# Weight-splitting work shared out again among the Scalar, GpSimd and Vector engines: an output-projection unit and the last block-boundary unit

A Trainium2 kernel in raw Bass, reviewed for correctness before it was run.

## The reference

~~~python
import numpy as np
import jax
import jax.numpy as jnp
def _softmax(x, axis=-1):
    return jax.nn.softmax(x, axis=axis)
def _gelu(x):
    return jax.nn.gelu(x, approximate=True)
def _silu(x):
    return jax.nn.silu(x)
def _sigmoid(x):
    return jax.nn.sigmoid(x)
def _layernorm(x, axis=-1, eps=1e-05):
    m = jnp.mean(x, axis=axis, keepdims=True)
    v = jnp.var(x, axis=axis, keepdims=True)
    return (x - m) / jnp.sqrt(v + eps)
def _scatter_add(tgt, idx, src, axis=0):
    return tgt.at[idx].add(src)
def _segment_sum(src, seg, n):
    return jax.ops.segment_sum(src, seg, n)
kernel_name = 'mk_flamingo_gated_d1_seqx_r4_e3b45e'
def setup_inputs(seed: int=0):
    np.random.seed(seed)
    _w = jnp.asarray
    def _rec_inputs():
        import jax
        import jax.numpy as jnp
        _rk = jax.random.key(seed)
        x = -0.0005207 + 1.001 * jax.random.normal(jax.random.fold_in(_rk, 1), (8, 256, 1024), jnp.float32)
        _lenS = 256 - jax.random.randint(jax.random.fold_in(_rk, 7), (8,), 0, max(1, 256 // 4) + 1, jnp.int32)
        _lenS2 = 256 - jax.random.randint(jax.random.fold_in(_rk, 8), (8,), 0, max(1, 256 // 4) + 1, jnp.int32)
        _ctx_4096P = jax.random.normal(jax.random.fold_in(_rk, 11), (8, 16, 1024), jnp.float32)
        _ctx_4096c = jax.random.dirichlet(jax.random.fold_in(_rk, 511), 0.3 * jnp.ones((16,), jnp.float32), (8, 256))
        _ctx_4096t = jnp.einsum('bsk,bkd->bsd', _ctx_4096c, _ctx_4096P)
        _ctx_4096t = _ctx_4096t * jax.lax.rsqrt(jnp.mean(jnp.square(_ctx_4096t)) + 1e-12) * 0.953939
        ctx_4096 = -0.00010331 + 0.999899 * (_ctx_4096t + 0.3 * jax.random.normal(jax.random.fold_in(_rk, 611), (8, 256, 1024), jnp.float32))
        _g = jax.random.normal(jax.random.fold_in(_rk, 9001), (2, 1), jnp.float32)
        _g = jnp.sign(_g) * jnp.maximum(jnp.abs(_g), 1.0) + (_g == 0) * 1.0
        g_xattn = _g[0]
        g_ffn = _g[1]
        return (x, ctx_4096, g_xattn, g_ffn)
    x, ctx_4096, g_xattn, g_ffn = _rec_inputs()
    def _L0_xattn_setup():
        import jax, jax.numpy as jnp
        import numpy as np
        B, Q, D = (8, 64, 1024)
        CTX = 1024
        H, KV, HD = (16, 4, 96)
        G = H // KV
        key = jax.random.key(seed)
        ks = jax.random.split(key, 6)
        s = 0.02
        return {'latents': jax.random.normal(ks[0], (B, Q, D), jnp.float32), 'context': jax.random.normal(ks[1], (B, CTX, D), jnp.float32), 'Wq': jax.random.normal(ks[2], (H * HD, D), jnp.float32) * s, 'Wk': jax.random.normal(ks[3], (KV * HD, D), jnp.float32) * s, 'Wv': jax.random.normal(ks[4], (KV * HD, D), jnp.float32) * s, 'Wo': jax.random.normal(ks[5], (D, H * HD), jnp.float32) * s}
    _L0_xattn_all = _L0_xattn_setup()
    _L0_xattn_in = {k: v for k, v in _L0_xattn_all.items() if k in ('Wq', 'Wk', 'Wv', 'Wo')}
    del _L0_xattn_all
    def _L0_ffn_setup():
        import jax, jax.numpy as jnp
        import numpy as np
        HID, INT, LAT, NE, K = (1024, 2048, 512, 8, 2)
        LN_EPS = 1e-05
        def _layernorm(x, gamma, beta):
            mu = jnp.mean(x, axis=-1, keepdims=True)
            var = jnp.var(x, axis=-1, keepdims=True)
            return (x - mu) * jax.lax.rsqrt(var + LN_EPS) * gamma + beta
        key = jax.random.key(seed)
        ks = jax.random.split(key, 8)
        s = lambda d: 1.0 / np.sqrt(d)
        return {'hidden_states': jax.random.normal(ks[0], (4, 512, HID), jnp.float32), 'gate_w': jax.random.normal(ks[1], (HID, NE), jnp.float32) * s(HID), 'up_w': jax.random.normal(ks[2], (HID, INT), jnp.float32) * s(HID), 'down_w': jax.random.normal(ks[3], (INT, HID), jnp.float32) * s(INT), 'fc1_w': jax.random.normal(ks[4], (HID, LAT), jnp.float32) * s(HID), 'fc2_w': jax.random.normal(ks[5], (LAT, HID), jnp.float32) * s(LAT), 'expert_w': jax.random.normal(ks[6], (LAT, LAT), jnp.float32), 'ln_gamma': jnp.ones((HID,), jnp.float32), 'ln_beta': jnp.zeros((HID,), jnp.float32)}
    _L0_ffn_all = _L0_ffn_setup()
    _L0_ffn_in = {k: v for k, v in _L0_ffn_all.items() if k in ('gate_w', 'up_w', 'down_w', 'fc1_w', 'fc2_w', 'expert_w', 'ln_gamma', 'ln_beta')}
    del _L0_ffn_all
    return {'x': x, 'ctx_4096': ctx_4096, 'g_xattn': g_xattn, 'g_ffn': g_ffn, 'L0_xattn_Wq': _L0_xattn_in['Wq'], 'L0_xattn_Wk': _L0_xattn_in['Wk'], 'L0_xattn_Wv': _L0_xattn_in['Wv'], 'L0_xattn_Wo': _L0_xattn_in['Wo'], 'L0_ffn_gate_w': _L0_ffn_in['gate_w'], 'L0_ffn_up_w': _L0_ffn_in['up_w'], 'L0_ffn_down_w': _L0_ffn_in['down_w'], 'L0_ffn_fc1_w': _L0_ffn_in['fc1_w'], 'L0_ffn_fc2_w': _L0_ffn_in['fc2_w'], 'L0_ffn_expert_w': _L0_ffn_in['expert_w'], 'L0_ffn_ln_gamma': _L0_ffn_in['ln_gamma'], 'L0_ffn_ln_beta': _L0_ffn_in['ln_beta']}
def reference(x, ctx_4096, g_xattn, g_ffn, L0_xattn_Wq, L0_xattn_Wk, L0_xattn_Wv, L0_xattn_Wo, L0_ffn_gate_w, L0_ffn_up_w, L0_ffn_down_w, L0_ffn_fc1_w, L0_ffn_fc2_w, L0_ffn_expert_w, L0_ffn_ln_gamma, L0_ffn_ln_beta):
    import jax
    import jax.numpy as jnp
    def _L0_xattn_ref(latents, context, Wq, Wk, Wv, Wo):
        import jax, jax.numpy as jnp
        import numpy as np
        B, Q, D = (8, 64, 1024)
        CTX = 1024
        H, KV, HD = (16, 4, 96)
        G = H // KV
        b, q_len, _ = latents.shape
        hidden = jnp.concatenate([context, latents], axis=1)
        s_len = hidden.shape[1]
        q = (latents @ Wq.T).reshape(b, q_len, H, HD)
        k = (hidden @ Wk.T).reshape(b, s_len, KV, HD)
        v = (hidden @ Wv.T).reshape(b, s_len, KV, HD)
        q = q.transpose(0, 2, 1, 3).reshape(b, KV, G, q_len, HD)
        k = k.transpose(0, 2, 1, 3)
        v = v.transpose(0, 2, 1, 3)
        scale = 1.0 / jnp.sqrt(jnp.asarray(HD, q.dtype))
        scores = jnp.einsum('bkgqd,bksd->bkgqs', q, k) * scale
        attn = jax.nn.softmax(scores.astype(jnp.float32), axis=-1).astype(q.dtype)
        out = jnp.einsum('bkgqs,bksd->bkgqd', attn, v)
        out = out.reshape(b, H, q_len, HD).transpose(0, 2, 1, 3).reshape(b, q_len, H * HD)
        return out @ Wo.T
    def _L0_ffn_ref(hidden_states, gate_w, up_w, down_w, fc1_w, fc2_w, expert_w, ln_gamma, ln_beta):
        import jax, jax.numpy as jnp
        import numpy as np
        HID, INT, LAT, NE, K = (1024, 2048, 512, 8, 2)
        LN_EPS = 1e-05
        def _layernorm(x, gamma, beta):
            mu = jnp.mean(x, axis=-1, keepdims=True)
            var = jnp.var(x, axis=-1, keepdims=True)
            return (x - mu) * jax.lax.rsqrt(var + LN_EPS) * gamma + beta
        logits = jnp.einsum('bsh,he->bse', hidden_states, gate_w)
        routing_weights, selected_experts = jax.lax.top_k(logits, K)
        h = jax.nn.relu(jnp.einsum('bsh,hi->bsi', hidden_states, up_w)) ** 2
        shared_out = jnp.einsum('bsi,ih->bsh', h, down_w)
        x_latent = jnp.einsum('bsh,hl->bsl', hidden_states, fc1_w)
        expert_out = jnp.einsum('bsl,lm->bsm', x_latent, expert_w)
        moe_out = expert_out * jnp.sum(routing_weights, axis=-1, keepdims=True)
        routed_out = jnp.einsum('bsl,lh->bsh', moe_out, fc2_w)
        return _layernorm(shared_out + routed_out, ln_gamma, ln_beta)
    x = x + jnp.tanh(g_xattn[0]) * _L0_xattn_ref(_layernorm(x, axis=-1), ctx_4096, L0_xattn_Wq, L0_xattn_Wk, L0_xattn_Wv, L0_xattn_Wo)
    x = x + jnp.tanh(g_ffn[0]) * _L0_ffn_ref(_layernorm(x, axis=-1), L0_ffn_gate_w, L0_ffn_up_w, L0_ffn_down_w, L0_ffn_fc1_w, L0_ffn_fc2_w, L0_ffn_expert_w, L0_ffn_ln_gamma, L0_ffn_ln_beta)
    return x
_drawn_inputs = setup_inputs
def setup_inputs(seed=0):
    import zlib
    import numpy as np
    out = dict(_drawn_inputs(seed))
    spreads = {'L0_ffn_ln_gamma': (1.0, 0.2), 'L0_ffn_ln_beta': (0.0, 0.1)}
    factors = {'L0_xattn_Wq': 2.762, 'L0_xattn_Wk': 2.723}
    for name, (base, spread) in spreads.items():
        noise = np.random.default_rng([zlib.crc32(name.encode()), seed]).standard_normal(out[name].shape)
        drawn = base * np.exp(spread * noise) if base else spread * noise
        out[name] = jnp.asarray(drawn.astype(out[name].dtype))
    for name, factor in factors.items():
        out[name] = (out[name] * factor).astype(out[name].dtype)
    return out
~~~

## The kernel before

This version passed the check below.

Parts that the change does not touch are left out, as marked.

~~~python
from contextlib import ExitStack
import concourse.bass as bass
from concourse import mybir
from concourse.alu_op_type import AluOpType as ALU
F32 = mybir.dt.float32
F32R = mybir.dt.float32r
ACT = mybir.ActivationFunctionType
AX = mybir.AxisListType
BATCH, SEQ, DIM = 8, 256, 1024
KV, GROUP, HD = 4, 4, 96
INT, LAT, EXPERTS = 2048, 512, 8
EPS = 1e-5
SCALE = float(HD) ** -0.5
P = 128
TOK = 512
BLOCKS = BATCH * SEQ // TOK
BPB = TOK // SEQ
TT = TOK // P
KC = DIM // P
HT = 3
OT = KV * HT
UT = INT // P
LT = LAT // P
HALF = DIM // 2
KVW = HT * P + KV * HD
GPAD = 66
DC = (LT + UT) // 2
MXW = TT * GROUP + P - GROUP
U_CTX = 0
U_Q00 = U_CTX + KC
U_X = U_Q00 + 1
U_Q = U_X + KC - 1
U_O = U_Q + KV * HT
U_FC1 = U_O + 2 * (OT // 2)
U_UP0 = U_FC1 + LT
U_EXP = U_UP0 + 2
U_UP2 = U_EXP + LT // 2
U_DOWN = U_UP2 + UT - 2
UNITS = U_DOWN + 2 * DC
assert UNITS % 2 == 0
UNIT_UP = [U_UP0, U_UP0 + 1] + [U_UP2 + j for j in range(UT - 2)]
EARLY = 4
PRING = 6
NBANK = 8
def steps_main():
    s = [("kv", 0, kc) for kc in range(KC)] + [("q", 0, 0)] + [("kv", 1, kc) for kc in range(KC)]
    s += [("q", 0, 1), ("max", 0, 0), ("max", 0, 1), ("q", 0, 2), ("max", 0, 2), ("max", 0, 3), ("q", 1, 0),
          ("maxT", 0), ("q", 1, 1)]
    for g in range(KV):
        n = g + 1
        if g == 0:
            order = [("max", n, 0), ("score", g, 0), ("q", n, 2), ("max", n, 1), ("score", g, 1), ("pv", g, 0),
                     ("max", n, 2), ("score", g, 2), ("pv", g, 1)]
        elif n < KV:
            order = [("max", n, 0), ("score", g, 0), ("q", n, 1), ("pv", g, 0), ("max", n, 1), ("score", g, 1),
                     ("q", n, 2), ("max", n, 2), ("score", g, 2), ("pv", g, 1)]
        else:
            order = [("score", g, 0), ("score", g, 1), ("pv", g, 0), ("score", g, 2), ("pv", g, 1)]
        order += [("max", n, 3), ("score", g, 3), ("pv", g, 2), ("q", n + 1, 0), ("maxT", n), ("pv", g, 3)]
        s += [x for x in order if x[1] < KV]
    s += [("o", h, c) for h in range(2) for c in range(OT // 2)]
    a = s.index(("pv", KV - 1, 3))
    s[a], s[a + 1] = s[a + 1], s[a]
    s += [("ln2T", kc) for kc in range(KC)]
    s += [("gate",), ("fc1", 0), ("fc1", 1), ("gateT",), ("fc1", 2), ("rbc",), ("fc1", 3), ("up", 0), ("up", 1)]
    s += [("exp", j) for j in range(LT)] + [("up", j) for j in range(2, UT)]
    for c in range(DC):
        s += [("down", 0, c)]
        if 2 <= c < KC + 2:
            s += [("ln1T", c - 2)]
    s += [("down", 1, c) for c in range(DC)]
    return s
STEPS = steps_main()
def riders():
    r = {("q", 0, 2): [(h, tt, 4 * h + tt) for h in (0, 1) for tt in range(TT)],
         ("q", 1, 0): [(2, tt, 1 + tt) for tt in range(TT)] + [(3, tt, 4 + tt) for tt in range(TT)]}
    r = {s: [(("max", 0, h, tt), at) for h, tt, at in v] for s, v in r.items()}
    r["q", 1, 1] = [(("maxT", 0), 2)]
    for g in range(KV - 1):
        for n in range(4):
            r["score", g, n] = [(("max", g + 1, n, tt), min(tt + 1, 3)) for tt in range(TT)]
    return r
RIDERS = riders()
def bank_plan():
    jobs = []
    for s in STEPS:
# ... lines 87 to 138 left out
LO_DVE = [k for k in range(KV * 16) if k in (1, 3, 5, 7) or k - (KV - 1) * 16 in (3, 7, 15)]
LO_POOL = [k for k in range(KV * 16 + LT + UT) if k not in LO_DVE]
VECTOR_STEPS = vector_steps()
BANK, FILLS = bank_plan()
MEAN_LINKS = 4
AHEAD_LINKS = 2 + 2 * (1 + MEAN_LINKS)
DVE_LINKS = 2 * KV * 4 + 4 * (1 + MEAN_LINKS) + TT + 2 + 3
FILLS_AHEAD = [1] * NBANK
# ... lines 147 to 154 left out
def unit_of(s):
# ... lines 156 to 161 left out
    if s[0] == "fc1":
        return U_FC1 + s[1]
    if s[0] == "exp" and s[1] % 2 == 0:
        return U_EXP + s[1] // 2
# ... lines 166 to 185 left out
def split_plan():
    plan = {}
    for k, s in enumerate(STEPS):
# ... lines 189 to 191 left out
        if s[0] == "q":
            follows = next(x for x in STEPS[k + 1:] if x[0] not in ("max", "maxT"))
            s = follows if follows[0] == "score" else s
        plan.setdefault(s, []).append(u + 2)
    return plan
SPLITS = split_plan()
ENDS = unit_ends()
COUNTED = [u for u in range(UNITS) if u not in ENDS]
# ... lines 200 to 204 left out
def layer_kernel(nc, x, ctxT, g_x, g_f, w_kv, w_q, w_o, w_fc1, w_exp, w_up, w_down, w_gate, gamma, beta, out):
    ctx = ExitStack()
    with ctx:
        sem = lambda name: ctx.enter_context(nc.semaphore(name))
# ... lines 209 to 262 left out
        moe_lo = place("moe_lo", [P, LT, TOK], F32R, r_qb + 2 * K4)
        w_st = place("w_st", [P, 2, DIM], F32, r_ws)
        w_hi = place("w_hi", [P, 2, DIM], F32R, r_wh)
        w_lo = place("w_lo", [P, 2, DIM], F32R, r_wl)
        ident = place("ident", [P, P], F32, region(4 * P))
        gate_w = place("gate_w", [P, KC, GPAD], F32R, region(4 * KC * GPAD))
# ... lines 269 to 288 left out
        bank = [ctx.enter_context(nc.psum_tensor(f"bank{b}", [P, TOK], F32)) for b in range(NBANK)]
        full = [sem(f"bank_full{b}") for b in range(NBANK)]
        read = [sem(f"bank_read{b}") for b in range(NBANK)]
        w_loaded = [Count(sem(f"w_loaded{s}"), UNITS // 2, step=16) for s in range(2)]
        w_hi_done = Count(sem("w_hi_done"), UNITS)
        w_ready = Count(sem("w_ready"), UNITS)
        w_used = Count(sem("w_used"), len(COUNTED))
        c_loaded = [Count(sem(f"c_loaded{s}"), KC // 2, step=16) for s in range(2)]
# ... lines 297 to 341 left out
        def unit_dram(u):
# ... lines 343 to 346 left out
            if u < U_O:
                return w_q[u - U_Q], DIM
            if u < U_FC1:
                return w_o[u - U_O], DIM
            if u < U_UP0:
                return w_fc1[u - U_FC1], DIM
            if U_EXP <= u < U_UP2:
                return w_exp[u - U_EXP], DIM
# ... lines 355 to 366 left out
        def late_tiles(c):
            return range(2 * c + 2, min(2 * c + 4, OT)) if c else ()
        def may_split(u, last):
            return u < UNITS or not last
        @block.sync
        def _(sp):
            def load_unit(i, u, ahead=None):
                src, n = unit_dram(u)
                if ahead is None:
                    sp.wait_ge(w_ready.sem, w_ready.at(i, u + 1 - 2))
                sp.dma_start(w_st[:, u % 2, 0:n], src).then_inc(w_loaded[u % 2].sem, 16)
            def load_ctx(i, kc):
                if kc >= 2:
# ... lines 380 to 395 left out
            HEAD = KC
# ... lines 397 to 399 left out
            def store(i, tt):
                sp.wait_ge(y_ready.sem, y_ready.at(i, tt + 1))
                waited(sp)
                sp.dma_start(out_rows[i, tt], y[:, tt, :]).then_inc(out_stored.sem, 16)
            def body(i, last):
                for u in range(HEAD, UNITS):
                    load_unit(i, u)
                    if U_O + 2 <= u < U_O + 2 + TT:
# ... lines 408 to 411 left out
                        sp.dma_start(x2[:, tt, :], x_rows[i, tt]).then_inc(xres_loaded[tt].sem, 16)
                    if u == U_FC1 - 2:
                        sp.wait_ge(o_ready.sem, o_ready.at(i, OT - EARLY))
                        sp.dma_start(gam[:, :], gamma.partition_broadcast(P)).then_inc(gb_loaded.sem, 16)
                        sp.dma_start(bet[:, :], beta.partition_broadcast(P)).then_inc(gb_loaded.sem, 16)
                    if u == U_DOWN - 4 and not last:
                        b, v = fill(i, ("exp", LT - 1))
                        sp.wait_ge(read[b], v + 1)
                        waited(sp)
                        load_rows(i + 1)
                if not last:
                    unit_used(sp, i, UNITS - 4)
                    waited(sp)
                    for u in range(HEAD):
# ... lines 426 to 435 left out
        def _(act):
            copy = lambda o, i_: nc.scalar.activation(o, i_, ACT.Copy)
            def split_w(i, u, ahead=None):
                n = unit_dram(u % UNITS)[1]
                if ahead is None:
                    unit_used(act, i, u - 2)
                i, u = (i, u) if u < UNITS else (i + 1, u - UNITS)
                act.wait_ge(w_loaded[u % 2].sem, w_loaded[u % 2].at(i, u // 2 + 1))
                copy(w_hi[:, u % 2, 0:n], w_st[:, u % 2, 0:n]).then_inc(w_hi_done.sem, 1)
            def split_c(i, kc):
                act.wait_ge(c_loaded[kc % 2].sem, c_loaded[kc % 2].at(i, kc // 2 + 1))
# ... lines 447 to 473 left out
            for n in range(2):
                split_c(0, n)
                split_w(0, n, ahead=True)
            for kc in range(KC):
                b = when_full("ahead", ("ln1T", kc))
                copy(x_hi[:, kc, :], bank[b][:, :]).then_inc(x1_hi.sem, 1)
            def body(i, last):
                for s in STEPS:
# ... lines 482 to 523 left out
                        n = s[1] * 4 + s[2]
                        if n >= 2:
                            b, v = fill(i, ("pv", (n - 2) // 4, (n - 2) % 4))
                            act.wait_ge(read[b], v + 1)
                        b = when_full(i, s)
                        slot = inv_guess[32 * (n % 2):32 * (n % 2) + 32]
                        nc.scalar.activation(slot, bank[b][96:128, :].rearrange("p (h s) -> p h s", h=2),
                                             ACT.Ln).then_inc(ln_done.sem, 1)
                        act.wait_ge(ln_done.sem, ln_done.at(i, n + 1))
                        nc.scalar.activation(slot, slot, ACT.Exp, scale=-1.0).then_inc(inv_ready.sem, 1)
                        if s[1:] == (KV - 2, 2):
                            for t in range(EARLY):
                                copy(o_part(True, t), o32[:, t, :]).then_inc(o_hi_done.sem, 1)
                    elif kind == "ln2T":
                        b = when_full(i, s)
                        copy(x_hi[:, s[1], :], bank[b][:, :]).then_inc(x2_hi.sem, 1)
                    elif kind == "ln1T" and not last:
                        b = when_full(i, s)
                        copy(x_hi[:, s[1], :], bank[b][:, :]).then_inc(x1_hi.sem, 1)
                    elif kind == "gate":
                        b = when_full(i, s)
                        copy(gate_log[0:GPAD, :], bank[b][0:GPAD, :]).then_inc(read[b], 1)
                    elif kind == "rbc":
                        b = when_full(i, s)
                        copy(r_bc[:, :], bank[b][:, :]).then_inc(read[b], 1)
                    elif kind == "fc1":
                        b = when_full(i, s)
                        copy(lat_hi[:, s[1], :], bank[b][:, :]).then_inc(lat_hi_done.sem, 1)
                    elif kind in ("exp", "up"):
                        n = t32_order(s)
                        b = when_full(i, s)
                        if kind == "up":
                            lo_done(act, i, KV * 16 + n - 2)
                            nc.scalar.activation(t32[:, n % 2, :], bank[b][:, :], ACT.Relu).then_inc(relu_done.sem, 1)
                        if kind == "up" and may_split(u + 2, last):
                            split_w(i, u + 2)
                        b, v = fill(i, s)
                        act.wait_ge(read[b], v + 1)
                        dst = moe_hi[:, s[1], :] if kind == "exp" else h_hi[:, s[1], :]
                        copy(dst, t32[:, n % 2, :]).then_inc(t_hi_done.sem, 1)
                    elif kind == "down" and s[2] == DC - 1:
                        for tt in range(TT):
                            b = when_full(i, ("down", s[1], tt))
                            copy(y[:, tt, s[1] * HALF:(s[1] + 1) * HALF], bank[b][:, :]).then_inc(read[b], 1)
                            if s[1] == 1 and last:
                                guess_rstd(i, 3 + tt, slice(tt, tt + 1))
                    if kind == "o" and s[1:] == (1, OT // 2 - 2):
                        guess_rstd(i, 1, slice(0, 2))
                        act.wait_ge(ln2_scales.sem, ln2_scales.at(i, 1))
                        act.wait_ge(o_ready.sem, o_ready.at(i, OT - EARLY))
                        for tt in range(2):
                            layernorm2(tt)
                    if kind == "o" and s[1:] == (1, OT // 2 - 1):
                        guess_rstd(i, 2, slice(2, 4))
                        act.wait_ge(ln2_scales.sem, ln2_scales.at(i, 2))
                        layernorm2(2)
                    for v in SPLITS.get(s, ()):
                        if may_split(v, last):
                            split_w(i, v)
                    if kind == "kv" and s[1] == 0 and s[2] + 2 < KC:
                        split_c(i, s[2] + 2)
                    if kind == "down" and s[1] == 1 and s[2] >= DC - 2 and not last:
                        split_c(i + 1, s[2] - (DC - 2))
                    if kind == "down" and s[1:] == (0, 1) and not last:
                        guess_rstd(i, 3)
                    if kind == "down" and s[1:] == (1, DC - 1) and not last:
                        guess_rstd(i, 4)
            over_blocks(act, body)
        @block.gpsimd
        def _(pool):
            def lo(out_, x32, hi):
                return nc.gpsimd.tensor_tensor(out_, x32, hi.bitcast(F32), ALU.subtract)
            def split_w(i, u):
                i, u = (i, u) if u < UNITS else (i + 1, u - UNITS)
                n = unit_dram(u)[1]
                pool.wait_ge(w_hi_done.sem, w_hi_done.at(i, u + 1))
                lo(w_lo[:, u % 2, 0:n], w_st[:, u % 2, 0:n], w_hi[:, u % 2, 0:n]).then_inc(w_ready.sem, 1)
            def split_c(i, kc):
                pool.wait_ge(c_hi_done.sem, c_hi_done.at(i, kc + 1))
                lo(c_lo[:, kc % 2, :], c_st[:, kc % 2, :], c_hi[:, kc % 2, :]).then_inc(c_ready.sem, 1)
            pool.sem_inc(out_stored.sem, out_stored.credit)
            for b in range(NBANK):
                pool.sem_inc(read[b], 1)
            nc.gpsimd.memset(ident[:, :], 0.0).then_inc(zeroed, 1)
            nc.gpsimd.memset(gate_w[:, :, :].bitcast(F32), 0.0).then_inc(zeroed, 1)
            pool.wait_ge(zeroed, 2)
            nc.gpsimd.affine_select(out=ident[:, :], in_=ident[:, :], compare_op=ALU.not_equal, fill=1.0, base=0,
                                    pattern=[[-1, P]], channel_multiplier=1).then_inc(ident_ready, 1)
            pool.wait_ge(gate_hi_done, 1)
            lo(gate_w[:, :, 32:32 + EXPERTS], gate_st[:, :, :], gate_w[:, :, 0:EXPERTS]).then_inc(gate_ready, 1)
            for n in range(2):
                split_c(0, n)
                split_w(0, n)
            def body(i, last):
                for s in STEPS:
                    kind, u = s[0], unit_of(s)
                    if kind == "up" and may_split(u + 2, last):
                        split_w(i, u + 2)
                    if kind == "kv" and s[1:] == (0, KC - 1):
                        b, v = fill(i, ("kv", 0, 0))
                        pool.wait_ge(full[b], v)
                        waited(pool)
                        nc.gpsimd.memset(v_hi[:, :, :, :, HD:P].rearrange("p c t g d -> p (c t g) d").bitcast(F32),
                                         1.0).then_inc(ones_ready.sem, 1)
                    elif kind == "score":
                        for kt in range(4):
                            k = s[1] * 16 + s[2] * 4 + kt
                            if k in LO_DVE:
                                continue
                            b, v = fill(i, s + (kt,))
                            pool.wait_ge(read[b], v + 1)
                            lo(p_lo[:, k % PRING].rearrange("p b s -> p (b s)"), t32[:, k % 2, :],
                               p_hi[:, k % PRING].rearrange("p b s -> p (b s)")).then_inc(lo_ready.sem, 1)
                    elif s == ("pv", KV - 2, 2):
                        for t in range(EARLY):
                            pool.wait_ge(o_hi_done.sem, o_hi_done.at(i, t + 1))
                            lo(o_part(False, t), o32[:, t, :], o_part(True, t)).then_inc(oe_ready.sem, 1)
                    elif kind == "gate":
                        b, v = fill(i, ("ln2T", KC - 1))
# ... lines 643 to 645 left out
                    elif kind in ("exp", "up"):
                        n = t32_order(s)
                        pool.wait_ge(t_hi_done.sem, t_hi_done.at(i, n + 1))
                        hi, dst = (moe_hi, moe_lo) if kind == "exp" else (h_hi, h_lo)
                        lo(dst[:, s[1], :], t32[:, n % 2, :], hi[:, s[1], :]).then_inc(lo_ready.sem, 1)
                    for v in SPLITS.get(s, ()):
                        if may_split(v, last):
                            split_w(i, v)
                    if kind == "kv" and s[1] == 0 and s[2] + 2 < KC:
                        split_c(i, s[2] + 2)
                    if kind == "down" and s[1] == 1 and s[2] >= DC - 2 and not last:
                        split_c(i + 1, s[2] - (DC - 2))
            over_blocks(pool, body)
        @block.vector
        def _(dve):
            v_ = nc.vector
            links = [0]
            def link(i, op):
                links[0] += 1
                op.then_inc(dve_chain.sem, 1)
                dve.wait_ge(dve_chain.sem, AHEAD_LINKS + dve_chain.at(i, links[0]) if i is not None else links[0])
            def when_full(i, job):
                b, v = fill(i, job)
                dve.wait_ge(full[b], v)
                return b
            def stats(src, tt, h):
                return v_.bn_stats(bn[:, tt, h, :], src[:, tt, h * HALF:(h + 1) * HALF])
            def variance(i, tiles):
                waited(dve)
                for tt in tiles:
                    op = v_.bn_aggr(mv[:, tt, :], bn[:, tt, :, :].rearrange("p a b -> p (a b)"))
# ... lines 677 to 679 left out
            def refine(i, ki, k, tiles):
                t = slice(tiles[0], tiles[-1] + 1)
                dve.wait_ge(rstd_guess.sem, rstd_guess.at(ki, k))
                link(i, v_.tensor_tensor(newt[:, t], rstd0[:, t], rstd0[:, t], ALU.mult))
                link(i, v_.scalar_tensor_tensor(newt[:, t], newt[:, t], -0.5, var[:, t], ALU.mult, ALU.mult))
# ... lines 685 to 688 left out
            def layernorm(dst, src, tt):
                return v_.tensor_scalar(dst[:, tt, :], src[:, tt, :], mv[:, tt, 0:1], rstd[:, tt:tt + 1],
                                        ALU.subtract, ALU.mult)
            def lo(out_, x32, hi):
                return v_.tensor_tensor(out_, x32, hi.bitcast(F32), ALU.subtract)
            def finish(i, tt):
# ... lines 695 to 698 left out
            link(None, v_.memset(row_max[:, :], 0.0))
            dve.wait_ge(ident_ready, 1)
            link(None, v_.tensor_scalar(neg_mask[:, :], ident[0:GROUP, 0:GROUP], -1.0, None, ALU.mult))
            for tt in range(TT):
                dve.wait_ge(x_loaded[tt].sem, 16)
                stats(rows, tt, 0)
                op = stats(rows, tt, 1)
# ... lines 706 to 711 left out
            for kc in range(KC):
                b = when_full("ahead", ("ln1T", kc))
                dve.wait_ge(x1_hi.sem, kc + 1)
                lo(x_lo[:, kc, :], bank[b][:, :], x_hi[:, kc, :]).then_inc(read[b], 1)
            dve.wait_ge(tanh_ready, 1)
            assert links[0] == AHEAD_LINKS, links[0]
            def body(i, last):
                links[0] = 0
                for s in VECTOR_STEPS:
                    kind = s[0]
                    if kind == "kv" and s[2] == KC - 1:
# ... lines 723 to 726 left out
                        for t in range(HT):
                            b = when_full(i, ("kv", src, t))
                            dve.wait_ge(kv_hi.sem, kv_hi.at(i, src * (HT + TT) + t + 1))
                            lo(k_lo[0:96, t, :, src, :], bank[b][0:96, :].rearrange("p (b s) -> p b s", b=BPB),
                               k_hi[0:96, t, :, src, :])
                            lo(k_lo[32 * t:32 * t + 32, 3, :, src, :],
                               bank[b][96:128, :].rearrange("p (b s) -> p b s", b=BPB),
                               k_hi[32 * t:32 * t + 32, 3, :, src, :]).then_inc(read[b], 1)
                        for tt in range(TT):
                            b = when_full(i, ("kv", src, HT + tt))
                            dve.wait_ge(kv_hi.sem, kv_hi.at(i, src * (HT + TT) + HT + tt + 1))
                            lo(v_lo[:, src, tt, :, :], bank[b][:, 0:KV * HD].rearrange("p (g d) -> p g d", g=KV),
                               v_hi[:, src, tt, :, 0:HD]).then_inc(read[b], 1)
                    elif kind == "q":
                        g, t = s[1:]
                        b = when_full(i, s)
                        dve.wait_ge(q_hi_done.sem, q_hi_done.at(i, g * HT + t + 1))
                        lo(q_lo[g % 2][0:96, t, :], bank[b][0:96, :], q_hi[g % 2][0:96, t, :])
                        lo(q_lo[g % 2][32 * t:32 * t + 32, 3, :], bank[b][96:128, :],
                           q_hi[g % 2][32 * t:32 * t + 32, 3, :]).then_inc(read[b], 1)
                    elif kind == "max":
                        g, h = s[1:]
                        if h == 0 and g:
                            b, v = fill(i, ("maxT", g - 1))
                            dve.wait_ge(full[b], v)
                        for tt in range(TT):
                            b = when_full(i, s + (tt,))
# ... lines 754 to 762 left out
                    elif kind == "pv":
# ... lines 764 to 766 left out
                        acc = bank[b][:, :].rearrange("p (h s) -> p h s", h=2)
                        dve.wait_ge(inv_ready.sem, inv_ready.at(i, g * 4 + n + 1))
                        r = slice(32 * (n % 2), 32 * (n % 2) + 32)
                        guess, inv = inv_guess[r], neg_inv[r]
# ... lines 771 to 773 left out
                        for j in range(HT):
                            r = slice(32 * j, 32 * j + 32)
                            if pair == 0:
                                op = v_.scalar_tensor_tensor(o_t[r, 0:2, bt, :], acc[r], -1.0, inv,
                                                             ALU.mult, ALU.mult)
                            else:
                                v_.scalar_tensor_tensor(o_t[r, 2, bt, :], acc[r, 0, :], -1.0, inv[:, 0, :],
                                                        ALU.mult, ALU.mult)
                                op = v_.scalar_tensor_tensor(o_t[96:128, j, bt, :], acc[r, 1, :], -1.0,
                                                             inv[:, 1, :], ALU.mult, ALU.mult)
                        op.then_inc(read[b], 1)
                    elif kind == "score":
                        for kt in range(4):
                            k = s[1] * 16 + s[2] * 4 + kt
                            if k in LO_DVE:
                                b, v = fill(i, s + (kt,))
                                dve.wait_ge(read[b], v + 1)
                                lo(p_lo[:, k % PRING].rearrange("p b s -> p (b s)"), t32[:, k % 2, :],
                                   p_hi[:, k % PRING].rearrange("p b s -> p (b s)")).then_inc(lo_ready_dve.sem, 1)
                    elif kind == "o" and s[1] == 0 and s[2] < OT // 2 - 1:
                        for t in late_tiles(s[2]):
                            dve.wait_ge(o_hi_done.sem, o_hi_done.at(i, t + 1))
                            lo(o_part(False, t), o32[:, t, :], o_part(True, t)).then_inc(o_ready.sem, 1)
                    elif kind == "o" and s[2] == OT // 2 - 1:
                        half = s[1]
                        for tt in range(TT):
                            b = when_full(i, ("o", half, tt))
                            xs = x2[:, tt, half * HALF:(half + 1) * HALF]
                            if half == 0:
                                dve.wait_ge(xres_loaded[tt].sem, xres_loaded[tt].at(i, 1))
                            op = v_.scalar_tensor_tensor(xs, bank[b][:, :], tg[:, 0:1], xs, ALU.mult, ALU.add)
                            op.then_inc(read[b], 1)
                            b, v = fill(i, ("o", half, tt))
                            dve.wait_ge(read[b], v + 1)
                            op = stats(x2, tt, half)
                            if half == 1 and tt % 2:
                                link(i, op)
                                variance(i, [tt - 1, tt])
                                refine(i, i, 1 + tt // 2, [tt - 1, tt])
                                t = slice(tt - 1, tt + 1)
                                v_.scalar_tensor_tensor(nmr[:, t], mv[:, t, 0], -1.0, rstd[:, t], ALU.mult,
                                                        ALU.mult).then_inc(ln2_scales.sem, 1)
                        if half == 1:
                            layernorm(rows, x2, TT - 1).then_inc(xn2_last.sem, 1)
                    elif kind == "ln2T":
                        b = when_full(i, s)
                        dve.wait_ge(x2_hi.sem, x2_hi.at(i, s[1] + 1))
                        lo(x_lo[:, s[1], :], bank[b][:, :], x_hi[:, s[1], :]).then_inc(read[b], 1)
                    elif kind == "gateT":
                        b = when_full(i, s)
                        t4 = bank[b][:, :].rearrange("p (t e) -> p t e", t=TT)
                        link(i, v_.tensor_copy(logits[:, :, :], t4[:, :, 0:EXPERTS]))
                        v_.tensor_tensor(logits[:, :, :], logits[:, :, :], t4[:, :, 32:32 + EXPERTS],
                                         ALU.add).then_inc(read[b], 1)
                        b, v = fill(i, s)
                        dve.wait_ge(read[b], v + 1)
                        waited(dve)
                        for tt in range(TT):
                            op = v_.max(top8[:, tt, :], logits[:, tt, :])
                        link(i, op)
                        link(i, v_.tensor_tensor(r_sum[:, :], top8[:, :, 0], top8[:, :, 1], ALU.add))
                        for tt in range(TT):
                            op = v_.tensor_scalar(r_diag[:, tt * P:(tt + 1) * P], ident[:, :], r_sum[:, tt:tt + 1],
                                                  None, ALU.mult)
                        op.then_inc(diag_ready.sem, 1)
                    elif kind == "fc1":
                        b = when_full(i, s)
                        dve.wait_ge(lat_hi_done.sem, lat_hi_done.at(i, s[1] + 1))
                        lo(lat_lo[:, s[1], :], bank[b][:, :], lat_hi[:, s[1], :]).then_inc(read[b], 1)
                    elif kind == "exp":
                        n = t32_order(s)
                        b, v = fill(i, ("rbc",))
                        dve.wait_ge(read[b], v + 1)
                        b = when_full(i, s)
                        lo_done(dve, i, KV * 16 + n - 2)
                        v_.tensor_tensor(t32[:, n % 2, :], bank[b][:, :], r_bc[:, :], ALU.mult).then_inc(read[b], 1)
                    elif kind == "up":
                        n = t32_order(s)
                        b = when_full(i, s)
                        dve.wait_ge(relu_done.sem, relu_done.at(i, s[1] + 1))
                        v_.scalar_tensor_tensor(t32[:, n % 2, :], bank[b][:, :], 0.0, t32[:, n % 2, :],
                                                ALU.max, ALU.mult).then_inc(read[b], 1)
                    elif kind == "down" and s[1:] == (0, 0) and not last:
                        for tt in range(TT):
                            dve.wait_ge(x_loaded[tt].sem, x_loaded[tt].at(i + 1, 1))
                            stats(rows, tt, 0)
                            op = stats(rows, tt, 1)
                        link(i, op)
                        mean_var(i, i, 3)
                        for tt in range(TT):
                            layernorm(rows, rows, tt).then_inc(xn_ready.sem, 1)
                    elif kind == "ln1T" and not last:
                        b = when_full(i, s)
                        dve.wait_ge(x1_hi.sem, x1_hi.at(i + 1, s[1] + 1))
                        lo(x_lo[:, s[1], :], bank[b][:, :], x_hi[:, s[1], :]).then_inc(read[b], 1)
                    elif kind == "down" and s[2] == DC - 1:
                        for tt in range(TT):
                            b, v = fill(i, ("down", s[1], tt))
                            dve.wait_ge(read[b], v + 1)
                            op = stats(y, tt, s[1])
                            if s[1] == 1 and last:
                                link(i, op)
                                variance(i, [tt])
                                for t in range(max(tt - 1, 0), tt + (tt == TT - 1)):
                                    refine(i, i, 3 + t, [t])
                                    finish(i, t)
                        if s[1] == 1 and not last:
                            link(i, op)
                            mean_var(i, i, 4)
                            for tt in range(TT):
                                finish(i, tt)
                    if kind == "down" and s[1:] == (0, 2):
                        dve.wait_ge(gb_loaded.sem, gb_loaded.at(i, 2))
                        v_.tensor_scalar(bet[:, :], bet[:, :], tg[:, 1:2], None, ALU.mult)
                        link(i, v_.tensor_scalar(gam[:, :], gam[:, :], tg[:, 1:2], None, ALU.mult))
                    elif kind == "down" and s[1] == 0 and 3 <= s[2] < 3 + TT:
                        tt = s[2] - 3
                        op = v_.tensor_tensor(x2[:, tt, :], x2[:, tt, :], bet[:, :], ALU.add)
                        if tt == TT - 1:
                            link(i, op)
                assert last or links[0] == DVE_LINKS, links[0]
            over_blocks(dve, body)
        @block.tensor
        def _(pe):
# ... lines 898 to 949 left out
            def body(i, last):
                for s in STEPS:
# ... lines 952 to 954 left out
                    units = {"o": OT // 2, "down": DC}.get(kind)
                    joined = units and s[1] == 1 and s[2] >= units - 2 and (kind == "o" or last)
                    if joined and s[2] == units - 2 or s == ("fc1", 0):
                        continue
                    if kind == "gate":
                        u = U_FC1
                    if u is not None:
                        if not joined:
                            pe.wait_ge(w_ready.sem, w_ready.at(i, u + 1))
                        wh, wl = w_hi[:, u % 2, :], w_lo[:, u % 2, :]
                    op = None
                    if kind == "kv":
# ... lines 967 to 1011 left out
                    elif kind == "score":
# ... lines 1013 to 1018 left out
                        A = HD + GROUP
# ... lines 1020 to 1043 left out
                    elif kind in ("o", "down"):
# ... lines 1045 to 1047 left out
                        for t in range(2 * (c - joined), 2 * c + 2):
                            v = u - c + t // 2
                            w = slice(t % 2 * HALF, (t % 2 + 1) * HALF)
                            wh, wl = w_hi[:, v % 2, w], w_lo[:, v % 2, w]
                            if kind == "o":
                                parts.append((t, o_part(True, t), o_part(False, t), wh, wl))
# ... lines 1054 to 1068 left out
                        for tt, some in order:
                            job, tok = (kind, half, tt), slice(tt * P, (tt + 1) * P)
                            b = when_free(i, job) if c == 0 else fill(i, job)[0]
                            if joined and tt == 0:
                                pe.wait_ge(w_ready.sem, w_ready.at(i, u + (some is p1)))
                            for t, ah, al, wh, wl in some:
                                op = split_product(bank[b][:, :], ah[:, tok], al[:, tok], wh, wl,
# ... lines 1076 to 1080 left out
                    elif kind == "ln2T":
                        for tt in range(TT if s[1] == 0 else 0):
# ... lines 1083 to 1086 left out
                            for kc in range(KC):
                                transpose_tile(i, ("ln2T", kc), tt)
                    elif kind == "ln1T" and not last:
                        if s[1] == 0:
                            pe.wait_ge(xn_ready.sem, xn_ready.at(i + 1, TT))
# ... lines 1092 to 1127 left out
def kernel(x, ctx_4096, g_xattn, g_ffn, L0_xattn_Wq, L0_xattn_Wk, L0_xattn_Wv, L0_xattn_Wo, L0_ffn_gate_w,
# ... lines 1129 to 1159 left out
    args = [nc.dram_tensor(k, a.shape, F32, kind="ExternalInput").ap() for k, a in arrays.items()]
    args.append(nc.dram_tensor("out", (BATCH * SEQ, DIM), F32, kind="ExternalOutput").ap())
# ... lines 1162 to 1165 left out
~~~

## The change

The change takes weight-splitting work off busy places in the schedule. The low half of the last output-projection unit, `U_LO_DVE = U_FC1 - 1`, is now computed on the Vector engine, which has spare time during the second half of the projection, so GpSimd skips it and can go on to the fc1 units. At a block's end the Scalar engine splits the high half of the next block's unit 1 between its last two copies of the down-projection result, so the next block's first weights are ready sooner.

~~~diff
--- before.py
+++ after.py
@@ -38,8 +38,9 @@
 U_DOWN = U_UP2 + UT - 2
 UNITS = U_DOWN + 2 * DC
 assert UNITS % 2 == 0
 UNIT_UP = [U_UP0, U_UP0 + 1] + [U_UP2 + j for j in range(UT - 2)]
+U_LO_DVE = U_FC1 - 1
 EARLY = 4
 PRING = 6
 NBANK = 8
 def steps_main():
@@ -564,8 +565,10 @@
                     elif kind == "down" and s[2] == DC - 1:
                         for tt in range(TT):
                             b = when_full(i, ("down", s[1], tt))
                             copy(y[:, tt, s[1] * HALF:(s[1] + 1) * HALF], bank[b][:, :]).then_inc(read[b], 1)
+                            if s[1] == 1 and not last and tt == TT - 2:
+                                split_w(i, u + 2)
                             if s[1] == 1 and last:
                                 guess_rstd(i, 3 + tt, slice(tt, tt + 1))
                     if kind == "o" and s[1:] == (1, OT // 2 - 2):
                         guess_rstd(i, 1, slice(0, 2))
@@ -577,9 +580,9 @@
                         guess_rstd(i, 2, slice(2, 4))
                         act.wait_ge(ln2_scales.sem, ln2_scales.at(i, 2))
                         layernorm2(2)
                     for v in SPLITS.get(s, ()):
-                        if may_split(v, last):
+                        if may_split(v, last) and v != UNITS + 1:
                             split_w(i, v)
                     if kind == "kv" and s[1] == 0 and s[2] + 2 < KC:
                         split_c(i, s[2] + 2)
                     if kind == "down" and s[1] == 1 and s[2] >= DC - 2 and not last:
@@ -593,8 +596,10 @@
         def _(pool):
             def lo(out_, x32, hi):
                 return nc.gpsimd.tensor_tensor(out_, x32, hi.bitcast(F32), ALU.subtract)
             def split_w(i, u):
+                if u == U_LO_DVE:
+                    return
                 i, u = (i, u) if u < UNITS else (i + 1, u - UNITS)
                 n = unit_dram(u)[1]
                 pool.wait_ge(w_hi_done.sem, w_hi_done.at(i, u + 1))
                 lo(w_lo[:, u % 2, 0:n], w_st[:, u % 2, 0:n], w_hi[:, u % 2, 0:n]).then_inc(w_ready.sem, 1)
@@ -814,8 +819,12 @@
                                 v_.scalar_tensor_tensor(nmr[:, t], mv[:, t, 0], -1.0, rstd[:, t], ALU.mult,
                                                         ALU.mult).then_inc(ln2_scales.sem, 1)
                         if half == 1:
                             layernorm(rows, x2, TT - 1).then_inc(xn2_last.sem, 1)
+                    elif kind == "o" and U_LO_DVE in SPLITS[s]:
+                        k = U_LO_DVE % 2
+                        dve.wait_ge(w_hi_done.sem, w_hi_done.at(i, U_LO_DVE + 1))
+                        lo(w_lo[:, k, :], w_st[:, k, :], w_hi[:, k, :]).then_inc(w_ready.sem, 1)
                     elif kind == "ln2T":
                         b = when_full(i, s)
                         dve.wait_ge(x2_hi.sem, x2_hi.at(i, s[1] + 1))
                         lo(x_lo[:, s[1], :], bank[b][:, :], x_hi[:, s[1], :]).then_inc(read[b], 1)
~~~

## The check

The check is the build for the chip, then a run in the instruction-level simulator with its race detector on. The run must end, and the outputs must be finite and agree with the reference within bounds. The ways it can end:

A. it passes
B. a data race: two accesses to the same memory (SBUF, PSUM or DRAM) that nothing orders, a PSUM bank conflict among them
C. a semaphore race: a wait that different increments can meet, or an increment or clear that is not ordered with a wait and can change what the wait sees
D. deadlock or hang: instructions wait on each other for ever, whether the build finds the cycle, the simulator stops, or the run times out
E. NaN or inf turns up in an output or on the way
F. wrong values: finite, but they differ from the reference by more than the check allows
G. a read of memory that was never written or still holds another tile's data, or an access out of bounds
H. the build refuses the kernel: no space, an operand or instruction that the hardware rules do not allow, or a check of the builder such as low-precision accumulation
I. the chip stops the program with an error

## The review, before the run

**Numbers.** `U_Q` = 16, `U_O` = 28, `U_FC1` = 40, `U_DOWN` = 62 and `UNITS` = 82, so `U_LO_DVE` = 39 in slot 1. `plan.setdefault(s, []).append(u + 2)` puts the split of unit 38 at ("o",1,2) and that of unit 39 at ("o",1,3). Steps ("o",1,4) and ("o",1,5) are joined on PE.

**Scalar move.** At ("down",1,9) `u` is 81, so `split_w(i, u + 2)` is unit 83, the one that `v != UNITS + 1` removes from the later loop. It happens once per non-last block, after unit 82, so the `w_hi_done` order holds. It waits for PE to finish unit 81, and PE's last token tile does not need Scalar's copy of tile 3. The split already stood ahead of `guess_rstd(i, 4)`, so no new cycle through the stores is visible. Safe.

**Data of unit 39.** DVE waits `w_hi_done.at(i, U_LO_DVE + 1)`. Scalar's copy of unit 39 waited for its load and for `unit_used(act, i, u - 2)`, which is PE done with unit 37. So `w_st`, `w_hi` and the old `w_lo` of slot 1 are ordered for DVE. The width is `DIM`, all operands start at the same partition, and the arithmetic is unchanged. No `link` is added, so the `DVE_LINKS` assertion stands.

**Progress.** DVE's new wait needs PE to pass ("o",1,3), which needs nothing from DVE after ("o",0,5). Scalar's `guess_rstd(i, 1, ...)` comes one step later. No deadlock, provided `VECTOR_STEPS` keeps this step. `SPLITS[s]` is reached for ("o",1,0..4), which should all have entries.

**Count of `w_ready`.** The total is still one increment per unit, 82 per block. The doubtful matter is which increment makes which value. Before, only GpSimd incremented it, in unit order, so value u + 1 meant units 0 to u. Now units 0 to 38 come from GpSimd, 39 from DVE and 40 onward from GpSimd.

- *DVE's 39 before GpSimd's 40.* GpSimd's 40 needs Scalar's high half of unit 40, which needs PE to finish unit 38. If the joined order interleaves tiles, as its waits suggest, PE has by then waited for value 40. Probably ordered.
- *GpSimd's 38 before DVE's 39.* This needs GpSimd's completion of 38 to reach DVE. DVE's only new wait is on `w_hi_done` = 40, a Scalar increment. Scalar got there through PE finishing unit 37, for which PE waited `w_ready` = 38, so GpSimd has finished unit 37 and nothing more is known. The load of 39 waits `w_ready.at(i, u + 1 - 2)`, also 38. No shown wait carries GpSimd's finish of 38 to SP, PE, Scalar or DVE before DVE increments.

The two increments are therefore concurrent. Value 39 can be units 0 to 38, or units 0 to 37 plus DVE's 39. Two waits sit on that value:

1. SP's load of unit 40 waits `w_ready` 39, then overwrites `w_st` slot 0, which GpSimd may still be reading for 38.
2. PE's joined step waits `w_ready.at(i, u + (some is p1))`, which is 39 for the first part, then reads `w_lo` slot 0, which GpSimd may still be writing.

In likely timing GpSimd starts 38 a whole PE unit earlier and wins, so values would come out right. That is timing and not an order. The Trainium skill's architecture overview says that engines run in parallel and synchronize only through semaphores. Elsewhere this kernel keeps `lo_ready` and `lo_ready_dve` apart for just this kind of sharing.

Least trust: the `.then_inc(w_ready.sem, 1)` on DVE. It needs a prior wait for `w_ready.at(i, U_LO_DVE)`, or a semaphore of its own.

Chances: A 17%, B 9%, C 66%, D 3%, E 0.5%, F 1%, G 0.5%, H 2.5%, I 0.5%.

Forecast: C

## The result

The version failed with a semaphore race.

~~~text
SemaphoreRace: DVE (I-5315) increments semaphore 119:w_ready from 39 to 40 and is not ordered after SP (I-327)'s wait for it >= 39, which can be met by Pool (I-3790) (incremented it to 39) and also by this update: on hardware the wait may pass after either.
~~~

## The repair

A later version passed the same check. Against the failing version:

~~~diff
--- before.py
+++ after.py
@@ -33,19 +33,18 @@
 U_O = U_Q + KV * HT
 U_FC1 = U_O + 2 * (OT // 2)
 U_UP0 = U_FC1 + LT
 U_EXP = U_UP0 + 2
 U_UP2 = U_EXP + LT // 2
 U_DOWN = U_UP2 + UT - 2
 UNITS = U_DOWN + 2 * DC
 assert UNITS % 2 == 0
 UNIT_UP = [U_UP0, U_UP0 + 1] + [U_UP2 + j for j in range(UT - 2)]
-U_LO_DVE = U_FC1 - 1
 EARLY = 4
 PRING = 6
 NBANK = 8
 def steps_main():
     s = [("kv", 0, kc) for kc in range(KC)] + [("q", 0, 0)] + [("kv", 1, kc) for kc in range(KC)]
     s += [("q", 0, 1), ("max", 0, 0), ("max", 0, 1), ("q", 0, 2), ("max", 0, 2), ("max", 0, 3), ("q", 1, 0),
           ("maxT", 0), ("q", 1, 1)]
     for g in range(KV):
         n = g + 1
@@ -591,20 +590,18 @@
                         guess_rstd(i, 3)
                     if kind == "down" and s[1:] == (1, DC - 1) and not last:
                         guess_rstd(i, 4)
             over_blocks(act, body)
         @block.gpsimd
         def _(pool):
             def lo(out_, x32, hi):
                 return nc.gpsimd.tensor_tensor(out_, x32, hi.bitcast(F32), ALU.subtract)
             def split_w(i, u):
-                if u == U_LO_DVE:
-                    return
                 i, u = (i, u) if u < UNITS else (i + 1, u - UNITS)
                 n = unit_dram(u)[1]
                 pool.wait_ge(w_hi_done.sem, w_hi_done.at(i, u + 1))
                 lo(w_lo[:, u % 2, 0:n], w_st[:, u % 2, 0:n], w_hi[:, u % 2, 0:n]).then_inc(w_ready.sem, 1)
             def split_c(i, kc):
                 pool.wait_ge(c_hi_done.sem, c_hi_done.at(i, kc + 1))
                 lo(c_lo[:, kc % 2, :], c_st[:, kc % 2, :], c_hi[:, kc % 2, :]).then_inc(c_ready.sem, 1)
             pool.sem_inc(out_stored.sem, out_stored.credit)
             for b in range(NBANK):
@@ -814,22 +811,18 @@
                             if half == 1 and tt % 2:
                                 link(i, op)
                                 variance(i, [tt - 1, tt])
                                 refine(i, i, 1 + tt // 2, [tt - 1, tt])
                                 t = slice(tt - 1, tt + 1)
                                 v_.scalar_tensor_tensor(nmr[:, t], mv[:, t, 0], -1.0, rstd[:, t], ALU.mult,
                                                         ALU.mult).then_inc(ln2_scales.sem, 1)
                         if half == 1:
                             layernorm(rows, x2, TT - 1).then_inc(xn2_last.sem, 1)
-                    elif kind == "o" and U_LO_DVE in SPLITS[s]:
-                        k = U_LO_DVE % 2
-                        dve.wait_ge(w_hi_done.sem, w_hi_done.at(i, U_LO_DVE + 1))
-                        lo(w_lo[:, k, :], w_st[:, k, :], w_hi[:, k, :]).then_inc(w_ready.sem, 1)
                     elif kind == "ln2T":
                         b = when_full(i, s)
                         dve.wait_ge(x2_hi.sem, x2_hi.at(i, s[1] + 1))
                         lo(x_lo[:, s[1], :], bank[b][:, :], x_hi[:, s[1], :]).then_inc(read[b], 1)
                     elif kind == "gateT":
                         b = when_full(i, s)
                         t4 = bank[b][:, :].rearrange("p (t e) -> p t e", t=TT)
                         link(i, v_.tensor_copy(logits[:, :, :], t4[:, :, 0:EXPERTS]))
                         v_.tensor_tensor(logits[:, :, :], logits[:, :, :], t4[:, :, 32:32 + EXPERTS],
~~~

## Which parts matter

Each of these was run through the same check:

- only the part of the repair at lines 600 to 601 (from `if u == U_LO_DVE:`) of the failing version: failed with a semaphore race, as before
- only the part of the repair at lines 823 to 826 (from `elif kind == "o" and U_LO_DVE in SPLITS[s]:`) of the failing version: deadlocked ("DeadlockException: Deadlock detected! / simulate(): machine quiescent with 44 timeline(s) still parked — deadlock: /   core 0 I-13170: parked on DeviceAcquire { device: Engine { engine: Activation, component: WAIT_STAGE }, role: OTHER, parts: DeviceParts { mask: 65535, mode: 0 } }")
- the repair without its part at lines 42 to 42 (from `U_LO_DVE = U_FC1 - 1`) of the failing version: passed the check

## Why

**The fault.** Two edits make up the move, and the second engine's increment is what races. On GpSimd, `if u == U_LO_DVE:` followed by `return` skips unit 39. On Vector, the new branch ends in `lo(w_lo[:, k, :], w_st[:, k, :], w_hi[:, k, :]).then_inc(w_ready.sem, 1)`. `w_ready` keeps one increment per unit but now has two incrementing engines.

Counted for block 0, taking `at(0, n)` as n (the definition of `Count` is left out):

- GpSimd's increment for unit 38 is meant to make 39.
- Vector's increment for unit 39 is meant to make 40.
- SP's load of unit 40 waits `w_ready.at(i, u + 1 - 2)`, which is 39. This is the one shown SP wait on `w_ready` for that value, and it fits the message.

Vector waits only for `w_hi_done.at(i, U_LO_DVE + 1)`, a Scalar increment. Behind it, Scalar waited for the load of unit 39 and for PE to finish unit 37. The load of 39 needs `w_ready` at 38, and PE's unit 37 needs it at 38. So GpSimd is known to have finished unit 37, and nothing shown carries its finish of unit 38 to Vector.

In the simulated run GpSimd came first ("incremented it to 39") and Vector followed, from 39 to 40. The reverse was equally allowed. SP's wait could then pass on units 0 to 37 plus 39, and the DMA could overwrite slot 0 of `w_st` while GpSimd was still reading unit 38 from it.

**The repair.** It removes both edits, so GpSimd makes every increment of `w_ready` again, in unit order, and value u + 1 again means units 0 to u. That cures the race, by giving up the move of work to Vector.

The runs of parts show that both pieces are needed:

- Dropping only the GpSimd skip failed as before. Vector still increments, and unit 39 is now counted twice, 83 per block.
- Dropping only the Vector branch deadlocked. Unit 39 is then counted by nobody, 81 per block.

For the deadlock, in code order: SP issues the load of unit 40 (wait 39) and then that of unit 41 (wait 40). On PE, the joined step waits `w_ready.at(i, u + (some is p1))`, 39 and then 40; its order of tiles and parts is left out, but if it takes both parts tile by tile, the wait for 40 comes before its products of unit 38 complete. GpSimd's split of unit 40 follows its split of 38 and needs Scalar's high half of 40, which waits for PE to finish unit 38. With unit 39 uncounted, value 40 can come only from GpSimd's unit 40. With that order PE waits for that value while holding the finish that unit 40 needs. The printed part of the tool message names one of 44 parked timelines, on Activation, so which wait stuck first is inferred.

The deletion of the constant `U_LO_DVE` has no part in it: the repair without it passed. The Scalar edits for the block boundary (`v != UNITS + 1` and the split at `tt == TT - 2`) stay in the passing version and are unrelated.

**Not settled.** Whether Vector could keep the work is open (not run). A separate semaphore would need SP and PE to wait on it where unit 39 matters, and later `w_ready` values to be renumbered. A prior wait by Vector for `w_ready` at 39 would order the two increments, so that Vector's could no longer take the place of GpSimd's in meeting a wait for 39. It would not order Vector's increment after SP's wait, and whether the checker would ask for that as well is not shown.

## On a chip

It could do harm: if Vector's increment landed before GpSimd finished unit 38, SP could overwrite `w_st` slot 0 under GpSimd's read, or PE could read `w_lo` slot 0 too early, giving wrong low halves with no error from the semaphore. In the simulated run GpSimd came first, and its unit 38 may start about one PE unit earlier, so the harm depends on timing. This rests on the code and on the Trainium skill's architecture overview, which says that engines run in parallel and synchronize only through semaphores; no chip run is shown.

## The review in hindsight

The review was right. What decided it was asking which increment makes which value after the incrementers were split, then following Vector's wait backwards to `w_ready` = 38: "GpSimd has finished unit 37 and nothing more is known." The first wait it listed, "SP's load of unit 40 waits `w_ready` 39", fits the wait the tool names. It also compared `lo_ready` and `lo_ready_dve`, where the same kernel already keeps the two engines' counts apart.

It offered two remedies, a prior wait for `w_ready.at(i, U_LO_DVE)` or a semaphore of its own. The prior wait would order the two increments with each other, which answers the message's "and also by this update"; it would not order Vector's increment after SP's wait. Neither remedy was run, so whether the checker would accept them is not shown.

The review cleared the moved Scalar split, and the passing version, which keeps it, bears that out.

## What to carry to other kernels

When work moves from one engine to another, look at the semaphore it increments as well as the data it touches. If a counter's values stand for "units 0 to u done", a second incrementing engine can break that meaning: check how its increment is ordered against the first engine's neighbouring ones and the waits on them. For each wait near the handover, ask whether some other set of increments could reach the same value. A correct total per block does not close the question, and a run in which the usual engine came first does not either.
